# A change to a kernel

A Trainium2 kernel in raw Bass. Each change is traced through the code before it is run; then its result is given, and at the end why.

## The inputs

From the reference program:

~~~python
kernel_name = 'mk_adaln_d1_jaxref_r8_967b26'
~~~

The reference program's inputs, by name, type and shape:

~~~text
L0_attn_x: float32 [1, 2048, 128]
L0_attn_w_qkv: float32 [384, 128]
L0_attn_w_gated: float32 [128, 128]
L0_attn_w_proj: float32 [128, 128]
L0_attn_gn_weight: float32 [128]
L0_attn_gn_bias: float32 [128]
L0_ffn_weight_q: int8 [128, 128]
L0_ffn_weight_scale: float32 [128]
L0_ffn_bias: float32 [128]
L0_c: float32 [1, 128]
L0_wmod: float32 [128, 768]
~~~

## The kernel

This version passes the check below. Parts that the changes do not touch are left out, as marked.

~~~python
from contextlib import ExitStack
import numpy as np
import concourse.bass as bass
from concourse import mybir
F32 = mybir.dt.float32
BF16 = mybir.dt.bfloat16
I32 = mybir.dt.int32
ALU = mybir.AluOpType
ACT = mybir.ActivationFunctionType
AX = mybir.AxisListType
P = 128
T = 2048
C = 128
H, D = 16, 8
L = 32
NJ = P // L
NG = H // NJ
TILES = T // P
GT = 2
GROUPS = TILES // GT
GW = GT * P
NC = GW // L
SLOTS = NC + 1
# ... lines 24 to 27 left out
WIDTHS = dict(ident=P, ropec=TILES * 2 * D, ropes=TILES * 2 * D, mask=P, qdec=L, vdec=H, jmask=NJ, kmask=L,
# ... lines 29 to 33 left out
CONSTS = _n
def constants():
# ... lines 36 to 40 left out
    scale = ((half + 0.4 * D) / (1.4 * D))[None, :].astype(np.float64) ** ((t - T // 2) / 512.0)[:, None]
# ... lines 42 to 44 left out
    ropec = np.stack([table(cos * scale, cos * scale), table(cos / scale, cos / scale)], axis=1)
    ropes = np.stack([table(-sin * scale, sin * scale), table(-sin / scale, sin / scale)], axis=1)
    by_tile = lambda a: a.reshape(TILES, P, 2 * D).transpose(1, 0, 2).reshape(P, TILES * 2 * D)
    p = np.arange(P)
    pos = np.arange(L)
    head_of = p // D
    j, s = p // L, p % L
    head = NJ * np.arange(NG)[None, :] + j[:, None]
    mask = (pos[None, None, :] >= s[:, None, None]) * gamma[head][:, :, None] ** (-float(L)) * D ** -0.5
    c = {
# ... lines 55 to 58 left out
        "qdec": gamma[head_of][:, None] ** pos[None, :],
        "vdec": gamma[None, :] ** (L - p % L)[:, None],
        "jmask": (head_of % NJ)[:, None] == np.arange(NJ)[None, :],
        "kmask": ((head_of % NJ)[:, None] == (pos // D)[None, :]) * D ** -0.5,
        "decay": np.where(np.arange(SLOTS)[None, :] == 0, 0.0, gamma[head_of][:, None] ** float(L)),
# ... lines 64 to 66 left out
def build(nc, x, wqkv, wgate, wproj, gnw, gnb, wq8, wscale, fbias, cvec, wmod, consts, out):
    with ExitStack() as ctx:
        def sb(name, shape, dt=F32):
            return ctx.enter_context(nc.sbuf_tensor(name, shape, dt))
        def sem(name):
            return ctx.enter_context(nc.semaphore(name))
        X = sb("X", [P, TILES, C])
        K = sb("K", [P, CONSTS])
# ... lines 75 to 77 left out
        Wmod = sb("Wmod", [C, 6 * C])
# ... lines 79 to 82 left out
        const = {k: K[:, a:b] for k, (a, b) in AT.items()}
        ones = sb("ones", [P, P])
        expo = sb("expo", [P, GT])
        silu_c = sb("silu_c", [C, 1])
        silu_b = sb("silu_b", [C, P])
        mcol = sb("mcol", [C, 2])
        mrow = sb("mrow", [P, 4, C])
# ... lines 90 to 93 left out
        cb1 = sb("cb1", [P, C])
        WpG = sb("WpG", [C, C])
        gscale = sb("gscale", [P, C])
        gbias = sb("gbias", [P, C])
# ... lines 98 to 102 left out
        st1 = sb("st1", [P, TILES, 6])
        mv1 = sb("mv1", [P, TILES, 2])
        ve1 = sb("ve1", [P, TILES])
        rs1 = sb("rs1", [P, TILES])
        XN = sb("XN", [P, 2, GT, C])
        HT = sb("HT", [C, 2, GW])
        SG = sb("SG", [C, T])
# ... lines 110 to 113 left out
        QT = sb("QT", [C, 2, GW])
        QG = sb("QG", [C, 2, NG, GW])
        KX = sb("KX", [C, 2, NC, NJ, L])
        VX = sb("VX", [P, 2, NC, NG, L])
        VB = sb("VB", [P, 2, GT, NJ, C])
        AM = sb("AM", [P, 3, NJ * P])
        KV = sb("KV", [C, 2, L, SLOTS])
        SC = sb("SC", [C, 2, L, SLOTS])
        DEC = sb("DEC", [C, L, SLOTS])
        Y = sb("Y", [C, T])
        gst = sb("gst", [C, GROUPS, 6])
        gmv = sb("gmv", [C, 2])
        ge2 = sb("ge2", [C, 2])
        ghead = sb("ghead", [C, 2])
        gsq = sb("gsq", [C, 1])
        gve = sb("gve", [C, 1])
        grs = sb("grs", [C, 1])
# ... lines 131 to 144 stand in the diff
        xs = sb("xs", [P, TILES])
        rx = sb("rx", [P, TILES])
        U = sb("U", [P, 2, GT, C])
        rbias = sb("rbias", [P, 2])
        XQ = sb("XQ", [C, 2, GW], BF16)
        OUT = sb("OUT", [P, 2, GT, C])
        def bank(name):
            return ctx.enter_context(nc.psum_tensor(name, [P, 512], F32))
        pH = bank("pH")
        pQ = [bank("pQ0"), bank("pQ1")]
        pR = bank("pR")
# ... lines 156 to 167 stand in the diff
        qg_zeroed, vb_zeroed, vx_zeroed = sem("qg_zeroed"), sem("vb_zeroed"), sem("vx_zeroed")
        silu_ready, silu_rows = sem("silu_ready"), sem("silu_rows")
        mod_psum, mcol_ready, mrow_ready = sem("mod_psum"), sem("mcol_ready"), sem("mrow_ready")
        mod_step = sem("mod_step")
        gates_ready = sem("gates_ready")
        ln1_stats, ln1_mv, ln1_ve, ln1_rstd = sem("ln1_stats"), sem("ln1_mv"), sem("ln1_ve"), sem("ln1_rstd")
        xn_ready, ht_psum, ht_ready = sem("xn_ready"), sem("ht_psum"), sem("ht_ready")
        qkv_psum, qkv_read = sem("qkv_psum"), sem("qkv_read")
        g_psum, g_ready = sem("g_psum"), sem("g_ready")
        rope_parts, qk_ready, vd_ready = sem("rope_parts"), sem("qk_ready"), sem("vd_ready")
# ... lines 178 to 183 stand in the diff
        y_psum, y_ready, gn_stats = sem("y_psum"), sem("y_ready"), sem("gn_stats")
        gn_step, gn_psum, gn_ve, gn_rstd, gn_ready = (sem("gn_step"), sem("gn_psum"), sem("gn_ve"), sem("gn_rstd"),
                                                      sem("gn_ready"))
# ... lines 187 to 192 stand in the diff
        ffn_psum, out_ready = sem("ffn_psum"), sem("out_ready")
        out_stored = [sem("out_stored0"), sem("out_stored1")]
        x_tiles = x.rearrange("(n p) c -> p n c", p=P)
        out_tiles = out.rearrange("(n p) c -> p n c", p=P)
        block = ctx.enter_context(nc.Block())
        @block.sync
        def _(sp):
# ... lines 200 to 209 stand in the diff
            sp.dma_start(Gn[:, 0:1], gnw).then_inc(out_weights_loaded, 16)
            sp.dma_start(Gn[:, 1:2], gnb).then_inc(out_weights_loaded, 16)
            sp.dma_start(Frow[:, 0, :], wscale.partition_broadcast(P)).then_inc(out_weights_loaded, 16)
            sp.dma_start(Frow[:, 1, :], fbias.partition_broadcast(P)).then_inc(out_weights_loaded, 16)
            def spread_v(g):
                b = g % 2
                sp.wait_ge(vd_ready, GT * (g + 1))
                if g >= 2:
                    sp.wait_ge(kv_psum, g - 1)
                for m in range(NJ):
                    rows = slice(L * m, L * m + L)
# ... lines 221 to 227 stand in the diff
                    rows = slice(L * q, L * q + L)
# ... lines 229 to 240 stand in the diff
            for g in range(GROUPS):
                sp.wait_ge(out_ready, GT * (g + 1))
                sp.dma_start(out_tiles[:, GT * g:GT * g + GT, :], OUT[:, g % 2, :, :]).then_inc(out_stored[g % 2], 16)
            for b in range(2):
                sp.wait_ge(out_stored[b], 16 * (GROUPS // 2))
        @block.gpsimd
        def _(pool):
            pool.memset(ones[:], 1.0)
# ... lines 249 to 255 stand in the diff
                pool.tensor_scalar(ve[:, t], mv[:, t, 1], LN_EPS, None, ALU.add).then_inc(ve_ready, 1)
                pool.wait_ge(ve_ready, k)
                pool.tensor_tensor(rs[:, t], ve[:, t], expo[:], ALU.pow).then_inc(rs_ready, 1)
            def add_rotations(g):
                for i in range(GT):
                    n = GT * g + i
                    pool.wait_ge(rope_parts, 2 * (n + 1))
                    if g >= 2:
                        pool.wait_ge(kv_psum, g - 1)
# ... lines 265 to 273 stand in the diff
                    reciprocal_root(mv1, ve1, rs1, g + 1, ln1_mv, GT * (g + 2), ln1_ve, ln1_rstd, g + 2)
# ... lines 275 to 305 stand in the diff
                act.wait_ge(ht_psum, g + 1)
                if g >= 2:
                    act.wait_ge(g_psum, g - 1)
                act.activation(HT[:, b, :], pH[:, 0:GW], ACT.Identity, bias=mcol[:, 0:1], scale=mcol[:, 1:2])\
                    .then_inc(ht_ready, 1)
            def gate_in(g):
                act.wait_ge(g_psum, g + 1)
                act.activation(SG[:, GW * g:GW * g + GW], pH[:, GW:2 * GW], ACT.Silu).then_inc(g_ready, 1)
            def spread_k(g):
                act.wait_ge(consts_loaded, 16)
                act.wait_ge(kt_psum, g + 1)
                if g >= 2:
                    act.wait_ge(a_psum, GT * (g - 1))
                for j in range(NJ):
                    act.activation(KX[:, g % 2, :, j, :], pK[:, 0:GW].rearrange("p (n t) -> p n t", t=L), ACT.Copy,
                                   scale=const["jmask"][:, j:j + 1])\
                        .then_inc(kx_ready, 1)
            def spread_v(g):
                b = g % 2
                act.wait_ge(vx_zeroed, 1)
                act.wait_ge(vd_ready, GT * (g + 1))
                if g >= 2:
                    act.wait_ge(y_psum, g - 1)
                src = VD[:, b].rearrange("p i (q c) -> p i q c", q=NG)
                for m in range(NJ):
                    for j in range(NJ):
                        act.copy(VX[L * j:L * j + L, b, m::NJ, :, D * j:D * j + D],
                                 src[L * m:L * m + L, :, :, D * j:D * j + D]).then_inc(vx_ready, 1)
            def keep_y(g):
                act.wait_ge(y_psum, g + 1)
                act.copy(Y[:, GW * g:GW * g + GW], pY[:, 0:GW]).then_inc(y_ready, 1)
# ... lines 337 to 345 stand in the diff
                if g + 2 < GROUPS:
                    norm_in(g + 2)
                if g + 1 < GROUPS:
                    spread_v(g + 1)
                if g + 2 < GROUPS:
# ... lines 351 to 360 stand in the diff
                if g >= 2:
                    act.wait_ge(u_psum, g - 1)
                for i in range(GT):
# ... lines 364 to 381 stand in the diff
                dve.wait_ge(x_loaded[g], 16)
                for i in range(GT):
                    n = GT * g + i
                    dve.bn_stats(st1[:, n, :], X[:, n, :]).then_inc(ln1_stats, 1)
                for i in range(GT):
                    n = GT * g + i
                    dve.wait_ge(ln1_stats, n + 1)
                    dve.bn_aggr(mv1[:, n, :], st1[:, n, :]).then_inc(ln1_mv, 1)
            def ln1_apply(g):
                dve.wait_ge(ln1_rstd, g + 1)
                if g >= 2:
                    dve.wait_ge(ht_psum, g - 1)
                for i in range(GT):
                    n = GT * g + i
                    dve.tensor_scalar(XN[:, g % 2, i, :], X[:, n, :], mv1[:, n, 0:1], rs1[:, n:n + 1],
                                      ALU.subtract, ALU.mult).then_inc(xn_ready, 1)
            ropec = const["ropec"].rearrange("p (n a d) -> p n a d", n=TILES, a=2)
            ropes = const["ropes"].rearrange("p (n a r i) -> p n a r i", n=TILES, a=2, r=2)
            def rope(g, i):
                b = g % 2
                dve.wait_ge(consts_loaded, 16)
                n = GT * g + i
                ps = pQ[n % 2]
                dve.wait_ge(qkv_psum, n + 1)
                if n >= 2:
                    dve.wait_ge(qk_ready, n - 1)
                dve.tensor_tensor(T1[:, n % 2, :].rearrange("p (a h d) -> p a h d", a=2, h=H),
                                  ps[:, 0:2 * C].rearrange("p (a h d) -> p a h d", a=2, h=H),
                                  ropec[:, n, :, None, :].to_broadcast([P, 2, H, D]), ALU.mult)\
                    .then_inc(rope_parts, 1)
                for a in range(2):
                    src = ps[:, C * a:C * a + C].rearrange("p (h r i) -> p h r i", h=H, r=2)
                    ins = dve.tensor_tensor(
                        T2[:, n % 2, C * a:C * a + C].rearrange("p (h r i) -> p h r i", h=H, r=2),
                        src[:, :, ::-1, :], ropes[:, n, a, None, :, :].to_broadcast([P, H, 2, D // 2]), ALU.mult)
                ins.then_inc(rope_parts, 1)
                if i == 0 and g >= 2:
                    dve.wait_ge(vb_loaded[b], 16 * NJ * (g // 2))
                    dve.wait_ge(vx_ready, NJ * NJ * (g - 1))
                dve.tensor_tensor(VD[:, b, i, :].rearrange("p (h d) -> p h d", h=H),
                                  ps[:, 2 * C:3 * C].rearrange("p (h d) -> p h d", h=H),
                                  const["vdec"][:, :, None].to_broadcast([P, H, D]), ALU.mult)\
# ... lines 424 to 434 stand in the diff
                    dve.wait_ge(y_psum, g - 1)
                if g == 0:
                    dve.memset(KV[:, 0, :, 0:1], 0.0).then_inc(kv_ready, 1)
                else:
                    dve.wait_ge(states_ready, g)
                    dve.tensor_copy(KV[:, b, :, 0], SC[:, 1 - b, :, NC]).then_inc(kv_ready, 1)
                dve.wait_ge(kv_psum, g + 1)
                dve.tensor_tensor(KV[:, b, :, 1:SLOTS].rearrange("p e n -> p n e"),
                                  pR[:, GW:2 * GW].rearrange("p (n e) -> p n e", e=L),
                                  const["kmask"][:, None, :].to_broadcast([C, NC, L]), ALU.mult).then_inc(kv_ready, 1)
                dve.wait_ge(kv_ready, 2 * (g + 1))
                dve.tensor_tensor_scan(SC[:, b].rearrange("p e n -> p (e n)"), DEC[:].rearrange("p e n -> p (e n)"),
                                       KV[:, b].rearrange("p e n -> p (e n)"), 0.0, ALU.mult, ALU.add)\
                    .then_inc(states_ready, 1)
            def mask_scores(n):
# ... lines 450 to 452 left out
                dve.tensor_tensor(AM[:, n % 3, :].rearrange("p (m t) -> p m t", m=NJ),
                                  pA[n % 2][:].rearrange("p (m t) -> p m t", m=NJ),
                                  const["mask"][:, None, :].to_broadcast([P, NJ, P]), ALU.mult).then_inc(a_ready, 1)
            def group_stats(g):
                dve.wait_ge(y_ready, g + 1)
                dve.bn_stats(gst[:, g, :], Y[:, GW * g:GW * g + GW]).then_inc(gn_stats, 1)
            def gates():
                dve.wait_ge(mrow_ready, 1)
                raw = mrow[:, ::3, :]
                dve.scalar_tensor_tensor(gate_abs[:], raw, -1.0, raw, ALU.mult, ALU.max).then_inc(mod_step, 1)
                dve.tensor_scalar(gate_sgn[:], raw, 0.0, 2.0, ALU.is_ge, ALU.mult).then_inc(mod_step, 1)
                dve.tensor_scalar(cb1[:], mrow[:, 2, :], 1.0, None, ALU.add).then_inc(mod_step, 1)
# ... lines 465 to 469 left out
                dve.scalar_tensor_tensor(gate[:], gate_sgn[:], -1.0, gate_big[:], ALU.add, ALU.mult)\
                    .then_inc(mod_step, 1)
            def gated_weights():
                dve.wait_ge(mod_step, 8)
                dve.tensor_tensor(WpG[:], Wp[:], gate[:, 0, :], ALU.mult).then_inc(gates_ready, 1)
                dve.tensor_tensor(gbias[:], Frow[:, 1, :], gate[:, 1, :], ALU.mult).then_inc(gates_ready, 1)
                dve.tensor_tensor(gscale[:], Frow[:, 0, :], gate[:, 1, :], ALU.mult).then_inc(mod_step, 1)
                dve.wait_ge(mod_step, 9)
                dve.tensor_tensor(wf[:], wf0[:], gscale[:], ALU.mult).then_inc(mod_step, 1)
            def split_weights(k):
                part, rest, after = [(0, wf, wf1), (1, wf1, wf2), (2, wf2, None)][k]
                dve.wait_ge(mod_step, 10 + 2 * k)
                ins = dve.tensor_copy(wpart[:, part, :], rest[:])
                if after is None:
                    ins.then_inc(gates_ready, 1)
                else:
                    ins.then_inc(mod_step, 1)
# ... lines 487 to 492 stand in the diff
            dve.tensor_scalar(silu_b[:], silu_b[:], silu_c[:, 0:1], None, ALU.mult).then_inc(silu_rows, 1)
# ... lines 494 to 513 stand in the diff
                    decay_q(g + 1)
                for i in range(1, GT):
                    mask_scores(GT * g + i)
                if g + 1 < GROUPS:
                    states(g + 1)
                if g + 3 < GROUPS:
                    ln1(g + 3)
                if g + 2 < GROUPS:
                    for i in range(GT):
                        rope(g + 2, i)
                if g + 3 < GROUPS:
                    ln1_apply(g + 3)
# ... lines 526 to 533 left out
            group_stats(GROUPS - 1)
            dve.wait_ge(gn_stats, GROUPS)
# ... lines 536 to 538 left out
            dve.scalar_tensor_tensor(ge2[:, 1:2], gmv[:, 0:1], gmv[:, 0:1], gmv[:, 1:2], ALU.mult, ALU.add)\
                .then_inc(gn_step, 1)
            dve.wait_ge(gn_psum, 1)
            dve.tensor_copy(ghead[:], pR[:, 0:2]).then_inc(gn_step, 1)
            dve.wait_ge(gn_step, 3)
            dve.tensor_tensor(gsq[:], ghead[:, 0:1], ghead[:, 0:1], ALU.mult).then_inc(gn_step, 1)
            dve.wait_ge(gn_step, 4)
            dve.scalar_tensor_tensor(gve[:], ghead[:, 1:2], LN_EPS, gsq[:], ALU.add, ALU.subtract).then_inc(gn_ve, 1)
            dve.wait_ge(gn_rstd, 1)
            dve.tensor_tensor(gA[:], Gn[:, 0:1], grs[:], ALU.mult).then_inc(gn_ready, 1)
            dve.wait_ge(gn_ready, 1)
# ... lines 550 to 622 stand in the diff
                for i in range(GT):
                    ins = pe.transpose(pH[:, P * i:P * i + P], XN[:, g % 2, i, :], ident)
                ins.then_inc(ht_psum, 1)
            def project_qkv(g, i):
                n = GT * g + i
                pe.wait_ge(weights_loaded, 32)
                pe.wait_ge(ht_ready, g + 1)
                if n >= 2:
                    pe.wait_ge(vd_ready, n - 1)
                pe.matmul(pQ[n % 2][:, 0:3 * C], HT[:, g % 2, P * i:P * i + P], Wqkv[:], start=True, stop=True)\
                    .then_inc(qkv_psum, 1)
            def project_gate(g):
                pe.matmul(pH[:, GW:2 * GW], Wg[:], HT[:, g % 2, :], start=True, stop=True).then_inc(g_psum, 1)
            def transpose_qk(g):
                b = g % 2
                if g >= 1:
                    pe.wait_ge(kv_ready, 2 * g)
                    pe.wait_ge(kx_ready, NJ * g)
                for i in range(GT):
                    pe.wait_ge(qk_ready, GT * g + i + 1)
                    ins = pe.transpose(pR[:, P * i:P * i + P], QK[:, b, i, 0:C], ident)
                ins.then_inc(qt_psum, 1)
                for i in range(GT):
                    ins = pe.transpose(pK[:, P * i:P * i + P], QK[:, b, i, C:2 * C], ident)
                ins.then_inc(kt_psum, 1)
# ... lines 648 to 654 stand in the diff
                        ins = pe.matmul(pR[ch, GW + P * i:GW + P * i + P], QK[:, b, i, C + L * q:C + L * q + L],
                                        VB[:, b, i, :, ch], start=True, stop=True)
                ins.then_inc(kv_psum, 1)
            def scores(g, i):
                b, n = g % 2, GT * g + i
                if n >= 2:
                    pe.wait_ge(a_ready, n - 1)
                for m in range(NJ):
                    t = slice(P * i + L * m, P * i + L * m + L)
                    ins = pe.matmul(pA[n % 2][:, P * m:P * m + P],
                                    KX[:, b, NJ * i + m, :, :].rearrange("p j s -> p (j s)"), QG[:, b, :, t],
                                    start=True, stop=True)
                ins.then_inc(a_psum, 1)
            def times_v(g, i):
                b, n = g % 2, GT * g + i
                pe.wait_ge(a_ready, n + 1)
                for m in range(NJ):
                    k = NJ * i + m
                    for q in range(NG):
                        ins = pe.matmul(pY[L * q:L * q + L, L * k:L * k + L], VX[:, b, k, q, :],
                                        AM[:, n % 3, P * m + L * q:P * m + L * q + L],
                                        start=(k == 0), stop=False, skip_group_check=True)
                ins.then_inc(y_partial, 1)
            def times_states(g):
                b = g % 2
                for k in range(NC):
                    for q in range(NG):
# ... lines 682 to 731 stand in the diff
                    pe.wait_ge(xq_ready, g - 1)
# ... lines 733 to 738 stand in the diff
                for i in range(GT):
                    for w in range(3):
                        ins = pe.matmul(pF[b][:, P * i:P * i + P], XQ[:, b, P * i:P * i + P], wpart[:, w, :],
# ... lines 742 to 752 stand in the diff
    a = {k: np.asarray(v) for k, v in inputs.items()}
    order = np.arange(C).reshape(H, D // 2, 2).transpose(0, 2, 1).reshape(C)
    rows = np.concatenate([order, C + order, 2 * C + np.arange(C)])
    arrays = {
        "x": a["L0_attn_x"].reshape(T, C),
        "wqkv": a["L0_attn_w_qkv"][rows].T,
# ... lines 759 to 766 left out
        "wmod": a["L0_wmod"],
        "consts": constants(),
# ... lines 769 to 776 left out
~~~

## The check

Each version is built for the chip and then run in the instruction-level simulator with its race detector on. The run must end, and the outputs must be finite and agree with the reference within bounds. A version can fail by a data race, a semaphore race, a deadlock, NaN or inf, wrong values, a read of memory that it has not written, or a refusal by the build. The simulator fills memory that was never written with NaN and refuses most reads of bytes that still belong to an earlier tile.

## Change 1, to the kernel above

~~~diff
--- before.py
+++ after.py
@@ -131,14 +131,16 @@
         gA = sb("gA", [C, 1])
         gmA = sb("gmA", [C, 1])
         gB = sb("gB", [C, 1])
-        TY = sb("TY", [C, 2, GW])
-        OT = sb("OT", [C, 2, GW])
+        TY = sb("TY", [C, 4, GW])
+        OT = sb("OT", [C, 4, GW])
         X2 = sb("X2", [P, 4, GT, C])
         XB = sb("XB", [P, 4, GT, C])
         st2 = sb("st2", [P, TILES, 6])
         mv2 = sb("mv2", [P, TILES, 2])
         ve2 = sb("ve2", [P, TILES])
         rs2 = sb("rs2", [P, TILES])
+        nb2 = sb("nb2", [P, TILES])
+        Z = sb("Z", [P, 2, GT, C])
         ZC = sb("ZC", [P, 2, GT, C])
         H2 = sb("H2", [P, 2, GT, C])
         am = sb("am", [P, TILES])
@@ -156,12 +158,14 @@
         pK = bank("pK")
         pA = [bank("pA0"), bank("pA1")]
         pY = bank("pY")
-        pP = [pA[0], pA[1]]
+        pP = [pA[0], pA[1], pY, pH]
         pU = [pR, pK]
         pF = [pQ[0], pQ[1]]
         x_loaded = [sem(f"x_loaded{g}") for g in range(GROUPS)]
         consts_loaded = sem("consts_loaded")
+        ident_loaded = sem("ident_loaded")
         mod_loaded = sem("mod_loaded")
+        mod_rows_loaded = sem("mod_rows_loaded")
         weights_loaded = sem("weights_loaded")
         out_weights_loaded = sem("out_weights_loaded")
         dve_set = sem("dve_set")
@@ -178,6 +182,7 @@
         qt_psum, qt_ready, kt_psum, kx_ready = sem("qt_psum"), sem("qt_ready"), sem("kt_psum"), sem("kx_ready")
         qg_loaded = [sem("qg_loaded0"), sem("qg_loaded1")]
         vb_loaded = [sem("vb_loaded0"), sem("vb_loaded1")]
+        qg_spread = sem("qg_spread")
         vx_ready = sem("vx_ready")
         kv_psum, kv_ready, states_ready = sem("kv_psum"), sem("kv_ready"), sem("states_ready")
         a_psum, a_ready, y_partial = sem("a_psum"), sem("a_ready"), sem("y_partial")
@@ -187,6 +192,7 @@
         ty_ready, ot_ready, proj_psum, x2_ready = sem("ty_ready"), sem("ot_ready"), sem("proj_psum"), sem("x2_ready")
         xb_ready = sem("xb_ready")
         ln2_stats, ln2_mv, ln2_ve, ln2_rstd = sem("ln2_stats"), sem("ln2_mv"), sem("ln2_ve"), sem("ln2_rstd")
+        nb2_ready = sem("nb2_ready")
         z_ready, zc_ready, h2_ready = sem("z_ready"), sem("zc_ready"), sem("h2_ready")
         amax_ready, xs_ready, rx_ready = sem("amax_ready"), sem("xs_ready"), sem("rx_ready")
         u_ready, u_psum, xq_ready = sem("u_ready"), sem("u_psum"), sem("xq_ready")
@@ -200,10 +206,14 @@
             def load_x(g):
                 sp.dma_start(X[:, GT * g:GT * g + GT, :], x_tiles[:, GT * g:GT * g + GT, :]).then_inc(x_loaded[g], 16)
             load_x(0)
+            sp.dma_start(K[:, 0:P], consts[:, 0:P]).then_inc(ident_loaded, 16)
             sp.dma_start(Wqkv[:], wqkv).then_inc(weights_loaded, 16)
             load_x(1)
+            sp.dma_start(K[:, P:CONSTS], consts[:, P:CONSTS]).then_inc(consts_loaded, 16)
             sp.dma_start(Wg[:], wgate).then_inc(weights_loaded, 16)
-            for g in range(2, GROUPS):
+            load_x(2)
+            sp.dma_start(Wmod[:, 2 * C:6 * C], wmod[:, 2 * C:6 * C]).then_inc(mod_rows_loaded, 16)
+            for g in range(3, GROUPS):
                 load_x(g)
             sp.dma_start(Wp[:], wproj).then_inc(out_weights_loaded, 16)
             sp.dma_start(W8[:], wq8).then_inc(out_weights_loaded, 16)
@@ -221,7 +231,7 @@
                     sp.dma_start(VB[rows, b, :, m, :], VD[rows, b, :, :]).then_inc(vb_loaded[b], 16)
             def spread_q(g):
                 b = g % 2
-                sp.wait_ge(qt_ready, g + 1)
+                sp.wait_ge(qt_ready, g)
                 if g >= 2:
                     sp.wait_ge(y_psum, g - 1)
                 for q in range(NG):
@@ -229,12 +239,9 @@
                     sp.dma_start(QG[rows, b, q, :], QT[rows, b, :]).then_inc(qg_loaded[b], 16)
             sp.wait_ge(vb_zeroed, 1)
             spread_v(0)
-            sp.wait_ge(qg_zeroed, 1)
-            spread_q(0)
+            spread_v(1)
             for g in range(GROUPS):
                 if g + 1 < GROUPS:
-                    if g == 0:
-                        spread_v(1)
                     spread_q(g + 1)
                 if g + 2 < GROUPS:
                     spread_v(g + 2)
@@ -249,7 +256,7 @@
             pool.memset(expo[:], -0.5)
             pool.memset(rbias[:, 0:1], ROUND)
             pool.memset(rbias[:, 1:2], -ROUND)
-            pool.memset(VB[:], 0.0).then_inc(vb_zeroed, 1)
+            pool.memset(VX[:], 0.0).then_inc(vx_zeroed, 1)
             def reciprocal_root(mv, ve, rs, g, mv_ready, n, ve_ready, rs_ready, k):
                 pool.wait_ge(mv_ready, n)
                 t = slice(GT * g, GT * g + GT)
@@ -265,9 +272,9 @@
                     pool.tensor_tensor(QK[:, g % 2, i, :], T1[:, n % 2, :], T2[:, n % 2, :], ALU.add)\
                         .then_inc(qk_ready, 1)
             reciprocal_root(mv1, ve1, rs1, 0, ln1_mv, GT, ln1_ve, ln1_rstd, 1)
+            reciprocal_root(mv1, ve1, rs1, 1, ln1_mv, GT * 2, ln1_ve, ln1_rstd, 2)
             pool.memset(QG[:], 0.0).then_inc(qg_zeroed, 1)
-            reciprocal_root(mv1, ve1, rs1, 1, ln1_mv, GT * 2, ln1_ve, ln1_rstd, 2)
-            pool.memset(VX[:], 0.0).then_inc(vx_zeroed, 1)
+            pool.memset(VB[:], 0.0).then_inc(vb_zeroed, 1)
             add_rotations(0)
             for g in range(1, GROUPS):
                 if g + 1 < GROUPS:
@@ -275,31 +282,26 @@
                 add_rotations(g)
             pool.wait_ge(gn_ve, 1)
             pool.tensor_tensor(grs[:], gve[:], expo[:, 0:1], ALU.pow).then_inc(gn_rstd, 1)
-            def gated(g):
-                pool.wait_ge(ty_ready, g + 1)
-                if g >= 2:
-                    pool.wait_ge(proj_psum, g - 1)
-                pool.tensor_tensor(OT[:, g % 2, :], TY[:, g % 2, :], SG[:, GW * g:GW * g + GW], ALU.mult)\
-                    .then_inc(ot_ready, 1)
-            gated(0)
-            gated(1)
-            for g in range(GROUPS):
-                reciprocal_root(mv2, ve2, rs2, g, ln2_mv, GT * (g + 1), ln2_ve, ln2_rstd, g + 1)
-                if g + 2 < GROUPS:
-                    gated(g + 2)
-                if g >= 4:
-                    pool.wait_ge(out_ready, GT * (g - 3))
-                pool.tensor_tensor(XB[:, g % 4], X2[:, g % 4], gbias[:, None, :].to_broadcast([P, GT, C]), ALU.add)\
-                    .then_inc(xb_ready, 1)
+            for g in range(GROUPS + 1):
+                if g < GROUPS:
+                    reciprocal_root(mv2, ve2, rs2, g, ln2_mv, GT * (g + 1), ln2_ve, ln2_rstd, g + 1)
+                    if g >= 4:
+                        pool.wait_ge(out_ready, GT * (g - 3))
+                    pool.tensor_tensor(XB[:, g % 4], X2[:, g % 4], gbias[:, None, :].to_broadcast([P, GT, C]),
+                                       ALU.add).then_inc(xb_ready, 1)
+                if g >= 1:
+                    h = g - 1
+                    pool.wait_ge(zc_ready, h + 1)
+                    if h >= 2:
+                        pool.wait_ge(u_ready, GT * (h - 1))
+                    pool.tensor_tensor(H2[:, h % 2], ZC[:, h % 2], mrow[:, 1:2, :].to_broadcast([P, GT, C]), ALU.add)\
+                        .then_inc(h2_ready, 1)
         @block.scalar
         def _(act):
             act.dma_start(Cc[:], cvec).then_inc(mod_loaded, 16)
-            act.dma_start(Wmod[:], wmod).then_inc(mod_loaded, 16)
-            act.dma_start(K[:], consts).then_inc(consts_loaded, 16)
+            act.dma_start(Wmod[:, 0:2 * C], wmod[:, 0:2 * C]).then_inc(mod_loaded, 16)
             act.wait_ge(mod_loaded, 32)
             act.activation(silu_c[:], Cc[:], ACT.Silu).then_inc(silu_ready, 1)
-            act.wait_ge(mod_psum, 1)
-            act.copy(mrow[:], pA[1][:].rearrange("p (a c) -> p a c", a=4)).then_inc(mrow_ready, 1)
             def norm_in(g):
                 b = g % 2
                 act.wait_ge(mcol_ready, 2)
@@ -337,9 +339,11 @@
             norm_in(0)
             gate_in(0)
             norm_in(1)
+            act.wait_ge(mod_psum, 2)
+            act.copy(mrow[:], pA[1][:].rearrange("p (a c) -> p a c", a=4)).then_inc(mrow_ready, 1)
+            spread_v(0)
+            spread_k(0)
             gate_in(1)
-            spread_k(0)
-            spread_v(0)
             for g in range(GROUPS):
                 if g + 1 < GROUPS:
                     spread_k(g + 1)
@@ -351,10 +355,18 @@
                     gate_in(g + 2)
                 keep_y(g)
             def normed_y(g):
-                if g >= 2:
-                    act.wait_ge(ot_ready, g - 1)
-                act.activation(TY[:, g % 2, :], Y[:, GW * g:GW * g + GW], ACT.Identity, bias=gB[:], scale=gA[:])\
+                if g >= 4:
+                    act.wait_ge(ot_ready, g - 3)
+                act.activation(TY[:, g % 4, :], Y[:, GW * g:GW * g + GW], ACT.Identity, bias=gB[:], scale=gA[:])\
                     .then_inc(ty_ready, 1)
+            def normed_x(g):
+                act.wait_ge(nb2_ready, g + 1)
+                if g >= 2:
+                    act.wait_ge(zc_ready, g - 1)
+                for i in range(GT):
+                    n = GT * g + i
+                    act.activation(Z[:, g % 2, i, :], X2[:, g % 4, i, :], ACT.Identity, bias=nb2[:, n:n + 1],
+                                   scale=rs2[:, n:n + 1]).then_inc(z_ready, 1)
             def quantize(g):
                 b = g % 2
                 act.wait_ge(rx_ready, g + 1)
@@ -364,18 +376,24 @@
                     n = GT * g + i
                     act.activation(U[:, b, i, :], H2[:, b, i, :], ACT.Identity, bias=rbias[:, 0:1],
                                    scale=rx[:, n:n + 1]).then_inc(u_ready, 1)
+            def unbias(g):
+                b = g % 2
                 act.wait_ge(u_psum, g + 1)
                 if g >= 2:
                     act.wait_ge(ffn_psum, g - 1)
                 act.activation(XQ[:, b, :], pU[b][:, 0:GW], ACT.Identity, bias=rbias[:, 1:2]).then_inc(xq_ready, 1)
             act.wait_ge(gn_ready, 2)
-            normed_y(0)
-            normed_y(1)
-            normed_y(2)
-            for g in range(GROUPS):
+            for g in range(3):
+                normed_y(g)
+            for g in range(GROUPS + 3):
                 if g + 3 < GROUPS:
                     normed_y(g + 3)
-                quantize(g)
+                if g < GROUPS:
+                    normed_x(g)
+                if 1 <= g <= GROUPS:
+                    quantize(g - 1)
+                if 2 <= g <= GROUPS + 1:
+                    unbias(g - 2)
         @block.vector
         def _(dve):
             def ln1(g):
@@ -424,11 +442,20 @@
                     .then_inc(vd_ready, 1)
             def decay_q(g):
                 dve.wait_ge(qt_psum, g + 1)
-                if g >= 2:
-                    dve.wait_ge(qg_loaded[g % 2], 16 * NG * (g // 2))
+                if g >= 3:
+                    dve.wait_ge(qg_loaded[g % 2], 16 * NG * (g // 2 - (g % 2 == 0)))
                 dve.tensor_tensor(QT[:, g % 2, :].rearrange("p (n t) -> p n t", t=L),
                                   pR[:, 0:GW].rearrange("p (n t) -> p n t", t=L),
                                   const["qdec"][:, None, :].to_broadcast([C, NC, L]), ALU.mult).then_inc(qt_ready, 1)
+            def decay_q_spread(g):
+                dve.wait_ge(qt_psum, g + 1)
+                dve.wait_ge(qg_zeroed, 1)
+                for q in range(NG):
+                    rows = slice(L * q, L * q + L)
+                    dve.tensor_tensor(QG[rows, g % 2, q, :].rearrange("p (n t) -> p n t", t=L),
+                                      pR[rows, 0:GW].rearrange("p (n t) -> p n t", t=L),
+                                      const["qdec"][rows, None, :].to_broadcast([L, NC, L]), ALU.mult)\
+                        .then_inc(qg_spread, 1)
             def states(g):
                 b = g % 2
                 if g >= 2:
@@ -487,6 +514,8 @@
                     dve.wait_ge(mod_step, 11 + 2 * k)
                     dve.tensor_tensor(after[:], rest[:], wpart[:, part, :], ALU.subtract).then_inc(mod_step, 1)
             ln1(0)
+            ln1(1)
+            ln1_apply(0)
             dve.wait_ge(silu_ready, 1)
             dve.memset(silu_b[:], 1.0).then_inc(mod_step, 1)
             dve.wait_ge(mod_step, 1)
@@ -494,20 +523,18 @@
             dve.wait_ge(mod_psum, 1)
             dve.tensor_copy(mcol[:, 0:1], pA[0][:, 0:1]).then_inc(mcol_ready, 1)
             dve.tensor_scalar(mcol[:, 1:2], pA[0][:, 1:2], 1.0, None, ALU.add).then_inc(mcol_ready, 1)
-            ln1_apply(0)
-            ln1(1)
             dve.wait_ge(consts_loaded, 16)
             dve.tensor_copy(DEC[:], const["decay"][:, None, :].to_broadcast([C, L, SLOTS])).then_inc(mod_step, 1)
+            ln1_apply(1)
             for i in range(GT):
                 rope(0, i)
-            ln1_apply(1)
             ln1(2)
-            decay_q(0)
+            rope(1, 0)
+            decay_q_spread(0)
+            rope(1, 1)
+            ln1_apply(2)
             dve.wait_ge(mod_step, 2)
-            for i in range(GT):
-                rope(1, i)
             states(0)
-            ln1_apply(2)
             for g in range(GROUPS):
                 mask_scores(GT * g)
                 if g + 1 < GROUPS:
@@ -550,73 +577,87 @@
             dve.tensor_tensor(gmA[:], ghead[:, 0:1], gA[:], ALU.mult).then_inc(gn_step, 1)
             dve.wait_ge(gn_step, 5)
             dve.tensor_tensor(gB[:], Gn[:, 1:2], gmA[:], ALU.subtract).then_inc(gn_ready, 1)
-            def ln2(g):
+            def gated(g):
+                dve.wait_ge(ty_ready, g + 1)
+                if g >= 4:
+                    dve.wait_ge(proj_psum, g - 3)
+                dve.tensor_tensor(OT[:, g % 4, :], TY[:, g % 4, :], SG[:, GW * g:GW * g + GW], ALU.mult)\
+                    .then_inc(ot_ready, 1)
+            def residual(g):
                 b = g % 4
                 dve.wait_ge(proj_psum, g + 1)
                 if g >= 4:
                     dve.wait_ge(xb_ready, g - 3)
-                    dve.wait_ge(zc_ready, GT * (g - 3))
+                    dve.wait_ge(z_ready, GT * (g - 3))
                 dve.tensor_tensor(X2[:, b], X[:, GT * g:GT * g + GT, :],
-                                  pP[g % 2][:, 0:GW].rearrange("p (i c) -> p i c", i=GT), ALU.add).then_inc(x2_ready, 1)
+                                  pP[b][:, 0:GW].rearrange("p (i c) -> p i c", i=GT), ALU.add).then_inc(x2_ready, 1)
+            def ln2(g):
                 dve.wait_ge(x2_ready, g + 1)
                 for i in range(GT):
-                    dve.bn_stats(st2[:, GT * g + i, :], X2[:, b, i, :]).then_inc(ln2_stats, 1)
+                    dve.bn_stats(st2[:, GT * g + i, :], X2[:, g % 4, i, :]).then_inc(ln2_stats, 1)
                 for i in range(GT):
                     n = GT * g + i
                     dve.wait_ge(ln2_stats, n + 1)
                     dve.bn_aggr(mv2[:, n, :], st2[:, n, :]).then_inc(ln2_mv, 1)
+            def shift(g):
+                t = slice(GT * g, GT * g + GT)
+                dve.wait_ge(ln2_rstd, g + 1)
+                dve.scalar_tensor_tensor(nb2[:, t], mv2[:, t, 0], -1.0, rs2[:, t], ALU.mult, ALU.mult)\
+                    .then_inc(nb2_ready, 1)
             def modulate(g):
-                b = g % 2
-                if g >= 2:
-                    dve.wait_ge(u_ready, GT * (g - 1))
-                for i in range(GT):
-                    n = GT * g + i
-                    dve.scalar_tensor_tensor(ZC[:, b, i, :], X2[:, g % 4, i, :], mv2[:, n, 0:1], cb1[:],
-                                             ALU.subtract, ALU.mult).then_inc(zc_ready, 1)
-                dve.wait_ge(ln2_rstd, g + 1)
-                for i in range(GT):
-                    n = GT * g + i
-                    dve.wait_ge(zc_ready, n + 1)
-                    dve.scalar_tensor_tensor(H2[:, b, i, :], ZC[:, b, i, :], rs2[:, n:n + 1], mrow[:, 1, :],
-                                             ALU.mult, ALU.add).then_inc(h2_ready, 1)
+                dve.wait_ge(z_ready, GT * (g + 1))
+                if g >= 2:
+                    dve.wait_ge(h2_ready, g - 1)
+                dve.tensor_tensor(ZC[:, g % 2], Z[:, g % 2], cb1[:, None, :].to_broadcast([P, GT, C]), ALU.mult)\
+                    .then_inc(zc_ready, 1)
+            def finish(g, i):
+                b, n = g % 2, GT * g + i
+                dve.wait_ge(ffn_psum, g + 1)
+                dve.wait_ge(xb_ready, g + 1)
+                if g >= 2:
+                    dve.wait_ge(out_stored[b], 16 * (g // 2))
+                dve.scalar_tensor_tensor(OUT[:, b, i, :], pF[b][:, P * i:P * i + P], xs[:, n:n + 1],
+                                         XB[:, g % 4, i, :], ALU.mult, ALU.add).then_inc(out_ready, 1)
             def scales(g):
                 t = slice(GT * g, GT * g + GT)
-                dve.wait_ge(h2_ready, GT * (g + 1))
+                dve.wait_ge(h2_ready, g + 1)
                 dve.tensor_reduce(am[:, t], H2[:, g % 2], AX.X, ALU.max, apply_absolute_value=True)\
                     .then_inc(amax_ready, 1)
+                if g >= 2:
+                    finish(g - 2, 0)
                 dve.wait_ge(amax_ready, g + 1)
                 dve.tensor_scalar(xs[:, t], am[:, t], Q_EPS, 1.0 / Q_MAX, ALU.max, ALU.mult).then_inc(xs_ready, 1)
+                if g >= 2:
+                    finish(g - 2, 1)
                 dve.wait_ge(xs_ready, g + 1)
                 dve.reciprocal(rx[:, t], xs[:, t]).then_inc(rx_ready, 1)
-            def finish(g):
-                b = g % 2
-                dve.wait_ge(ffn_psum, g + 1)
-                dve.wait_ge(xb_ready, g + 1)
-                if g >= 2:
-                    dve.wait_ge(out_stored[b], 16 * (g // 2))
-                for i in range(GT):
-                    n = GT * g + i
-                    dve.scalar_tensor_tensor(OUT[:, b, i, :], pF[b][:, P * i:P * i + P], xs[:, n:n + 1],
-                                             XB[:, g % 4, i, :], ALU.mult, ALU.add).then_inc(out_ready, 1)
-            for g in range(GROUPS + 2):
+            for g in range(3):
+                gated(g)
+            for g in range(GROUPS + 3):
+                if g < GROUPS:
+                    residual(g)
+                if 1 <= g <= GROUPS:
+                    modulate(g - 1)
                 if g < GROUPS:
                     ln2(g)
+                if g + 3 < GROUPS:
+                    gated(g + 3)
+                if g < GROUPS:
+                    shift(g)
                 if 1 <= g <= GROUPS:
-                    modulate(g - 1)
                     scales(g - 1)
-                if g >= 2:
-                    finish(g - 2)
+                if g > GROUPS:
+                    for i in range(GT):
+                        finish(g - 3, i)
         @block.tensor
         def _(pe):
             ident = const["ident"]
             pe.wait_ge(mod_loaded, 32)
             pe.wait_ge(silu_ready, 1)
             pe.matmul(pA[0][:, 0:1], Wmod[:, 0:C], silu_c[:], start=True, stop=True)
-            pe.matmul(pA[0][:, 1:2], Wmod[:, C:2 * C], silu_c[:], start=True, stop=True)
-            pe.wait_ge(silu_rows, 1)
-            pe.matmul(pA[1][:], silu_b[:], Wmod[:, 2 * C:6 * C], start=True, stop=True).then_inc(mod_psum, 1)
+            pe.matmul(pA[0][:, 1:2], Wmod[:, C:2 * C], silu_c[:], start=True, stop=True).then_inc(mod_psum, 1)
             def transpose_x(g):
-                pe.wait_ge(consts_loaded, 16)
+                pe.wait_ge(ident_loaded, 16)
                 pe.wait_ge(xn_ready, GT * (g + 1))
                 if g >= 1:
                     pe.wait_ge(g_ready, g)
@@ -648,7 +689,10 @@
             def chunk_states(g):
                 b = g % 2
                 pe.wait_ge(vb_loaded[b], 16 * NJ * (g // 2 + 1))
-                pe.wait_ge(qt_ready, g + 1)
+                if g == 0:
+                    pe.wait_ge(qg_spread, NG)
+                else:
+                    pe.wait_ge(qt_ready, g)
                 for i in range(GT):
                     for q in range(NG):
                         ch = slice(L * q, L * q + L)
@@ -682,50 +726,59 @@
                         ins = pe.matmul(pY[L * q:L * q + L, L * k:L * k + L], SC[:, b, :, k],
                                         QG[:, b, q, L * k:L * k + L], start=False, stop=True, skip_group_check=True)
                 ins.then_inc(y_psum, 1)
-            for g in range(2):
-                transpose_x(g)
-                for i in range(GT):
-                    project_qkv(g, i)
-                project_gate(g)
+            transpose_x(0)
+            for i in range(GT):
+                project_qkv(0, i)
+            project_gate(0)
+            transpose_x(1)
+            pe.wait_ge(mod_rows_loaded, 16)
+            pe.wait_ge(silu_rows, 1)
+            pe.matmul(pA[1][:], silu_b[:], Wmod[:, 2 * C:6 * C], start=True, stop=True).then_inc(mod_psum, 1)
+            project_qkv(1, 0)
             transpose_qk(0)
+            project_qkv(1, 1)
+            project_gate(1)
             chunk_states(0)
             pe.wait_ge(mrow_ready, 1)
             pe.wait_ge(mcol_ready, 2)
             for g in range(GROUPS):
                 b = g % 2
+                if g == 0:
+                    pe.wait_ge(qg_spread, NG)
+                else:
+                    pe.wait_ge(qg_loaded[b], 16 * NG * ((g + 1) // 2 if b else g // 2))
+                pe.wait_ge(kx_ready, NJ * (g + 1))
+                scores(g, 0)
                 if g + 1 < GROUPS:
                     transpose_qk(g + 1)
-                pe.wait_ge(qg_loaded[b], 16 * NG * (g // 2 + 1))
-                pe.wait_ge(kx_ready, NJ * (g + 1))
-                scores(g, 0)
+                scores(g, 1)
                 if g + 2 < GROUPS:
                     transpose_x(g + 2)
-                scores(g, 1)
                 pe.wait_ge(vx_ready, NJ * NJ * (g + 1))
                 if g >= 1:
                     pe.wait_ge(y_ready, g)
                 times_v(g, 0)
-                if g + 1 < GROUPS:
-                    chunk_states(g + 1)
                 if g + 2 < GROUPS:
                     project_qkv(g + 2, 0)
                 times_v(g, 1)
                 if g + 2 < GROUPS:
                     project_qkv(g + 2, 1)
                     project_gate(g + 2)
+                if g + 1 < GROUPS:
+                    chunk_states(g + 1)
                 pe.wait_ge(states_ready, g + 1)
                 times_states(g)
             pe.wait_ge(gn_step, 2)
             pe.matmul(pR[:, 0:2], const["heads"], ge2[:], start=True, stop=True).then_inc(gn_psum, 1)
             def project_out(g):
-                b = g % 2
+                b = g % 4
                 pe.wait_ge(ot_ready, g + 1)
-                if g >= 2:
-                    pe.wait_ge(x2_ready, g - 1)
+                if g >= 4:
+                    pe.wait_ge(x2_ready, g - 3)
                 for i in range(GT):
                     ins = pe.matmul(pP[b][:, P * i:P * i + P], OT[:, b, P * i:P * i + P], WpG[:], start=True, stop=True)
                 ins.then_inc(proj_psum, 1)
-            def feed_forward(g):
+            def transpose_u(g):
                 b = g % 2
                 pe.wait_ge(u_ready, GT * (g + 1))
                 if g >= 2:
@@ -733,6 +786,8 @@
                 for i in range(GT):
                     ins = pe.transpose(pU[b][:, P * i:P * i + P], U[:, b, i, :], ident)
                 ins.then_inc(u_psum, 1)
+            def feed_forward(g):
+                b = g % 2
                 pe.wait_ge(xq_ready, g + 1)
                 if g >= 2:
                     pe.wait_ge(out_ready, GT * (g - 1))
@@ -742,11 +797,15 @@
                                         start=(w == 0), stop=(w == 2))
                 ins.then_inc(ffn_psum, 1)
             pe.wait_ge(gates_ready, 3)
-            project_out(0)
-            for g in range(GROUPS):
-                if g + 1 < GROUPS:
-                    project_out(g + 1)
-                feed_forward(g)
+            for g in range(3):
+                project_out(g)
+            for g in range(GROUPS + 1):
+                if g < GROUPS:
+                    transpose_u(g)
+                if g >= 1:
+                    feed_forward(g - 1)
+                if g + 3 < GROUPS:
+                    project_out(g + 3)
 def kernel(**inputs):
     import concourse.bacc as bacc
     from concourse.bass_utils import run_bass_kernel_spmd as run
~~~

### Trace

1. Hunks in order.
 - Buffers: TY and OT go from 2 to 4 slots; nb2 and Z are new.
 - pP gains pY and pH. New semaphores: ident_loaded, mod_rows_loaded, qg_spread, nb2_ready.
 - SP: K and Wmod loads are split; spread_q(g) waits qt_ready g; spread_q(0) and the qg_zeroed wait go.
 - Pool: the memsets of VX, QG and VB are reordered. The tail loses gated and gains H2.
 - ACT: the mrow copy moves, spread_v(0) precedes gate_in(1), and normed_x and unbias appear.
 - DVE: decay_q counts change and decay_q_spread is new. Startup is reordered. Gated, residual, shift, modulate and interleaved finish form the tail.
 - PE: mod_psum is now incremented twice. chunk_states, scores and transpose_qk move. The tail is pipelined.

2. Space: TY and OT add 4096 B, Z 2048 B, nb2 64 B. The large buffers (X, Y, SG, QG, KX, VX, VB) are 8 KiB each, so the total stays far below 208 KiB.

3. Split loads. Cc and Wmod[:, 0:2C] give mod_loaded 32, which covers the two column matmuls. The 512-column matmul reads Wmod[:, 2C:6C] after `pe.wait_ge(mod_rows_loaded, 16)` and silu_b after silu_rows. `ident` is first in WIDTHS, so K[:, 0:P] holds it. PE reads const["heads"] without its own consts_loaded wait; it waits gn_step 2 from DVE, which waited consts_loaded. Closed.

4. mod_psum: DVE waits 1 and reads pA[0]; ACT waits 2 and reads pA[1]. Both increments are from PE matmuls, which the Trainium skill says complete in program order. scores follow mrow_ready and mcol_ready 2, so neither bank is overwritten early.

5. Does QG's DMA meet the memset? spread_q(1) waits qt_ready 1, from decay_q(1). DVE issued that after decay_q_spread(0), behind `dve.wait_ge(qg_zeroed, 1)`. Ordered. Slot 0 for group 0 is written by four DVE ops on quadrants 32q; input, constant and output share start partitions, one input is PSUM, and the output is fp32 SBUF. NG = 4 increments match `qg_spread, NG`. spread_q(2) reuses slot 0 after y_psum 1.

6. Counts. PE: g=1 waits qg_loaded[1] 64 (spread 1); g=2 waits [0] 64 (spread 2); g=7 waits [1] 256 (spreads 1,3,5,7); g=6 waits [0] 192 (2,4,6). decay_q(3) waits [1] 64; decay_q(4) waits [0] 64, spread 2; decay_q(2) is the first use of QT[0]. Can a later spread fill an earlier count? spread_q(3) waits decay_q(3) and y_psum 2, both after the waits for 64. No semaphore race.

7. pR collisions. transpose_qk(0) writes the left half; chunk_states(0) writes the right half only after qg_spread 4. For g≥1 it waits qt_ready g, which is decay_q(g). transpose_qk(g+1) waits kv_ready 2(g+1), after states(g) read the right half. pK waits kx_ready 4(g+1). Closed.

8. Startup deadlock. DVE: ln1(0), ln1(1), ln1_apply(0). Pool's two roots need ln1_mv 2 and 4, both met. PE emits the mod columns, transpose_x(0), project_qkv(0,·), the gate, then transpose_x(1), which needs xn_ready 4 and g_ready 1. DVE reaches ln1_apply(1) after mod_psum 1 and consts_loaded. project_qkv(1,0) needs vd_ready 1 from rope(0,0). DVE's decay_q_spread(0) needs transpose_qk(0), hence qk_ready 2; Pool gives it after its memsets. project_qkv(1,1) needs vd_ready 2, already given. rope(1,1) follows. SP's spread_v(1) before spread_q(1) needs vd_ready 4, which needs no spread_q. ACT's spread_v(0) needs vd_ready 2, spread_k(0) kt_psum 1, gate_in(1) g_psum 2, and PE passes project_gate(1) before any wait on them. No cycle.

9. Main loop, g=0. scores(0,0), transpose_qk(1) (kv_ready 2 from states(0); kx_ready 4), scores(0,1), transpose_x(2) (xn_ready 6, g_ready 2). times_v(0,0) has a_ready 1; project_qkv(2,0) needs ht_ready 3, ACT norm_in(2) after spread_k(1), and vd_ready 3. times_v(0,1) needs mask_scores(1), which follows decay_q(1). chunk_states(1) needs vb_loaded[1] 64 and qt_ready 1. DVE's states(1) waits kv_psum 2, but everything PE needs before chunk_states(1) was issued earlier on DVE. At g=3, project_qkv(5,0) waits vd_ready 9, from rope(4,0) of DVE trip 2. decay_q(4) needs spread_q(2), whose y_psum 1 is old. At g=7 only scores, times_v and times_states remain. The waits inside mask_scores and the extra DVE work after ln1_apply are left out, and unchanged.

10. Tail buffers. TY[g%4] waits ot_ready g-3; OT[g%4] waits proj_psum g-3; pP[g%4] waits x2_ready g-3: each names the user four groups back. X2 reuse waits xb_ready g-3 and z_ready 2(g-3), its Pool and ACT readers; bn_stats is earlier on DVE, and ln2 has waited ln2_stats for it. Z waits zc_ready g-1, ZC h2_ready g-1, and H2 u_ready 2(h-1). That last one follows rx_ready, so the reduction has also read H2. Are pY and pH free? ot_ready derives from ty_ready, after ACT's keep_y(7) and gate_in(7), and gn_ready needs all the group statistics. Free.

11. New operands. nb2 is -mean·rs2 after ln2_rstd; ACT forms rs2·X2 + nb2, then cb1 and mrow row 1 are applied: the same formula as before. rs2 from Pool reaches ACT through nb2_ready. Pool touches only SBUF. mrow reaches it through zc_ready, DVE having waited mrow_ready. `mrow[:, 1:2, :]` broadcasts from [P,1,C].

12. Tail deadlock, trip g. residual(g) needs project_out(g), PE trip g-3, behind transpose_u(g-3) and feed_forward(g-4); these need quantize(g-3) and unbias(g-4), supplied by DVE trip g-2. For g=3: transpose_u(0) needs rx_ready 1 from DVE trip 1. modulate(g-1) needs normed_x(g-1), ready after shift(g-1). gated(g+3) needs normed_y(g+3), at the head of ACT trip g; the preceding quantize(g-2) has DVE trip g-1. scales(g-1) needs Pool's H2(g-1), behind the root and XB of g; out_ready 2(g-3) is finish(g-4), DVE trip g-1.

13. finish(g-3) inside scales(g-1) needs feed_forward(g-3), PE trip g-2, behind transpose_u(g-2). That needs quantize(g-2) on ACT trip g-1, rx_ready g-1: DVE trip g-1. unbias(g-3) is in that same ACT trip. Available. Last trips: g=8 finishes 5, g=9 finishes 6, g=10 finishes 7. ACT at g=9 unbiases 7; PE at g=8 runs feed_forward(7). All 16 out_ready occur in order.

14. pU: transpose_u(g) waits xq_ready g-1, XQ waits ffn_psum g-1, pF waits out_ready 2(g-1). Each bank is read only after its full PE group. No collision.

15. Weighing: no fault found. The riskiest new access is the DMA spread_q(1) into QG after the direct qg_zeroed wait was removed; decay_q_spread's wait on qg_zeroed followed by qt_ready 1 closes it. The largest remaining doubt is the lines left out. The forecast is a pass.

Verdict before the run: it passes the check (chance of passing: 91 in 100).

### Result

The version passed the check.

## Why change 1 passed

A near version deadlocked:

~~~text
DeadlockException: Deadlock detected!
simulate(): machine quiescent with 60 timeline(s) still parked — deadlock:
  core 0 I-1117: parked on SemWait { wait: SyncWait { sync_type: semaphore, id: 163, ant_name: Some("ty_ready"), wait_mode: sem_ge_imm, wait_value: Some(4), wait_reg: None }, receive_overhead_ns: 7 }
  core 0 I-160: parked on SemWait { wait: SyncWait { sync_type: semaphore, id: 183, ant_name: Some("out_ready"), wait_mode: sem_ge_imm, wait_value: Some(2), wait_reg: None }, receive_overhead_ns: 0 }
[cut]
~~~

From that version to this one:

~~~diff
--- before.py
+++ after.py
@@ -387,8 +387,8 @@
                 normed_y(g)
             for g in range(GROUPS + 3):
+                if g + 3 < GROUPS:
+                    normed_y(g + 3)
                 if g < GROUPS:
                     normed_x(g)
-                if g + 3 < GROUPS:
-                    normed_y(g + 3)
                 if 1 <= g <= GROUPS:
                     quantize(g - 1)
~~~

The easiest place to break was the Activation tail. In DVE trip 0, `gated(3)` stands before `shift(0)`, and `gated(3)` begins with `dve.wait_ge(ty_ready, g + 1)`, which is 4. `shift(0)` gives `nb2_ready` 1, for which `normed_x(0)` waits. This version issues `normed_y(g + 3)` first in the trip. Its `normed_y(3)` is the fourth increment of `ty_ready` and has no wait of its own (`if g >= 4`), so `gated(3)` passes, `shift(0)` follows and `normed_x(0)` is released.

The near version put `normed_x(g)` first. `normed_x(0)` then waited for `shift(0)`, `shift(0)` stood behind `gated(3)`, and `gated(3)` waited for `normed_y(3)`, which stood behind `normed_x(0)`. The message shows a park on `ty_ready` at 4, the wait of `gated(3)`. The park on `out_ready` at 2 is likely SP's first store, `sp.wait_ge(out_ready, GT * (g + 1))`, and is a consequence. The Activation wait itself is not in the printed part of the message.

The deciding rule comes from the code, together with the Trainium skill's statement that ScalarE and VectorE queues are strict FIFO: a wait must not stand ahead of the instruction on which its own release depends.

The trace in hindsight. Step 12 decided it: it places `normed_y(g+3)` "at the head of ACT trip g", checks what precedes it, and puts `normed_x` after `shift`. It does not say that swapping the two closes a cycle, and step 15 names the `QG` zeroing as the riskiest access, where the near run points to this order. Step 9 rested partly on left-out lines, those inside `mask_scores` and after `ln1_apply`. For these inputs the pass settles the doubt about left-out lines in the simulator, not on a chip.

To carry over. When a tail is software-pipelined over in-order engines, check for each pair of engines that the producer of a look-ahead item (here `normed_y(g + 3)`) is issued before any wait whose release stands behind that item's consumer on the other engine.
